# Start-up rework: the layer-3 weight contraction moves to the tensor engine, and initial loads, zero fills, first H banks and start-up semaphores are split

A Trainium2 kernel in raw Bass, reviewed for correctness before it was run.

## The reference

~~~python
import numpy as np
import jax
import jax.numpy as jnp
def _softmax(x, axis=-1):
    return jax.nn.softmax(x, axis=axis)
def _gelu(x):
    return jax.nn.gelu(x, approximate=True)
def _silu(x):
    return jax.nn.silu(x)
def _sigmoid(x):
    return jax.nn.sigmoid(x)
def _layernorm(x, axis=-1, eps=1e-05):
    m = jnp.mean(x, axis=axis, keepdims=True)
    v = jnp.var(x, axis=axis, keepdims=True)
    return (x - m) / jnp.sqrt(v + eps)
def _scatter_add(tgt, idx, src, axis=0):
    return tgt.at[idx].add(src)
def _segment_sum(src, seg, n):
    return jax.ops.segment_sum(src, seg, n)
kernel_name = 'mk_rec_standalone_d1_rec_r8_4ff927'
def setup_inputs(seed: int=0):
    np.random.seed(seed)
    _w = jnp.asarray
    def _rec_inputs():
        import jax
        import jax.numpy as jnp
        _rk = jax.random.key(seed)
        r_feature_emb = -0.000611745 + 1.00059 * jax.random.normal(jax.random.fold_in(_rk, 1), (512, 39, 64), jnp.float32)
        return r_feature_emb
    r_feature_emb = _rec_inputs()
    def _L0_rec_setup():
        import jax, jax.numpy as jnp
        import numpy as np
        B, F, D = (1024, 39, 64)
        UNITS = [64, 64, 64]
        key = jax.random.key(seed)
        ks = jax.random.split(key, 16)
        inp = {'feature_emb': jax.random.normal(ks[0], (B, F, D), dtype=jnp.float32)}
        for i in range(3):
            inp[f'gw{i + 1}'] = jax.random.normal(ks[1 + i], (D, D), dtype=jnp.float32) * (1.0 / np.sqrt(D))
            inp[f'gb{i + 1}'] = jnp.zeros((D,), dtype=jnp.float32)
        m_prev = F
        for i, u in enumerate(UNITS):
            fan_in = F * m_prev
            inp[f'cw{i + 1}'] = jax.random.normal(ks[5 + i], (u, F, m_prev), dtype=jnp.float32) * (1.0 / np.sqrt(fan_in))
            inp[f'cb{i + 1}'] = jnp.zeros((u,), dtype=jnp.float32)
            m_prev = u
        inp['fcW'] = jax.random.normal(ks[9], (1, sum(UNITS)), dtype=jnp.float32) * (1.0 / np.sqrt(sum(UNITS)))
        inp['fcb'] = jnp.zeros((1,), dtype=jnp.float32)
        return inp
    _L0_rec_all = _L0_rec_setup()
    _L0_rec_in = {k: v for k, v in _L0_rec_all.items() if k in ('gw1', 'gb1', 'gw2', 'gb2', 'gw3', 'gb3', 'cw1', 'cb1', 'cw2', 'cb2', 'cw3', 'cb3', 'fcW', 'fcb')}
    del _L0_rec_all
    return {'r_feature_emb': r_feature_emb, 'L0_rec_gw1': _L0_rec_in['gw1'], 'L0_rec_gb1': _L0_rec_in['gb1'], 'L0_rec_gw2': _L0_rec_in['gw2'], 'L0_rec_gb2': _L0_rec_in['gb2'], 'L0_rec_gw3': _L0_rec_in['gw3'], 'L0_rec_gb3': _L0_rec_in['gb3'], 'L0_rec_cw1': _L0_rec_in['cw1'], 'L0_rec_cb1': _L0_rec_in['cb1'], 'L0_rec_cw2': _L0_rec_in['cw2'], 'L0_rec_cb2': _L0_rec_in['cb2'], 'L0_rec_cw3': _L0_rec_in['cw3'], 'L0_rec_cb3': _L0_rec_in['cb3'], 'L0_rec_fcW': _L0_rec_in['fcW'], 'L0_rec_fcb': _L0_rec_in['fcb']}
def reference(r_feature_emb, L0_rec_gw1, L0_rec_gb1, L0_rec_gw2, L0_rec_gb2, L0_rec_gw3, L0_rec_gb3, L0_rec_cw1, L0_rec_cb1, L0_rec_cw2, L0_rec_cb2, L0_rec_cw3, L0_rec_cb3, L0_rec_fcW, L0_rec_fcb):
    import jax
    import jax.numpy as jnp
    def _L0_rec_ref(feature_emb, gw1, gb1, gw2, gb2, gw3, gb3, cw1, cb1, cw2, cb2, cw3, cb3, fcW, fcb):
        import jax, jax.numpy as jnp
        import numpy as np
        B, F, D = (1024, 39, 64)
        UNITS = [64, 64, 64]
        X0 = feature_emb
        X = X0
        layers = [(gw1, gb1, cw1, cb1), (gw2, gb2, cw2, cb2), (gw3, gb3, cw3, cb3)]
        pools = []
        for gw, gb, cw, cb in layers:
            H = jnp.einsum('bhd,de->bhe', X0, gw) + gb
            Xn = jnp.einsum('bhd,bmd,ohm->bod', H, X, cw) + cb[None, :, None]
            pools.append(Xn.sum(axis=-1))
            X = Xn
        rep = jnp.concatenate(pools, axis=-1)
        return rep @ fcW.T + fcb
    y = _L0_rec_ref(r_feature_emb, L0_rec_gw1, L0_rec_gb1, L0_rec_gw2, L0_rec_gb2, L0_rec_gw3, L0_rec_gb3, L0_rec_cw1, L0_rec_cb1, L0_rec_cw2, L0_rec_cb2, L0_rec_cw3, L0_rec_cb3, L0_rec_fcW, L0_rec_fcb)
    return y
_drawn_inputs = setup_inputs
def setup_inputs(seed=0):
    import zlib
    import numpy as np
    out = dict(_drawn_inputs(seed))
    spreads = {'L0_rec_gb1': (0.0, 0.1),
     'L0_rec_gb2': (0.0, 0.1),
     'L0_rec_gb3': (0.0, 0.1),
     'L0_rec_cb1': (0.0, 0.1),
     'L0_rec_cb2': (0.0, 0.1),
     'L0_rec_cb3': (0.0, 0.1)}
    factors = {}
    for name, (base, spread) in spreads.items():
        noise = np.random.default_rng([zlib.crc32(name.encode()), seed]).standard_normal(out[name].shape)
        drawn = base * np.exp(spread * noise) if base else spread * noise
        out[name] = jnp.asarray(drawn.astype(out[name].dtype))
    for name, factor in factors.items():
        out[name] = (out[name] * factor).astype(out[name].dtype)
    return out
~~~

## The kernel before

This version passed the check below.

~~~python
from contextlib import ExitStack
import numpy as np
import concourse.bass as bass
from concourse import mybir
F32 = mybir.dt.float32
F32R = mybir.dt.float32r
ALU = mybir.AluOpType
ACT = mybir.ActivationFunctionType
AX_X = mybir.AxisListType.X
B, F, D = 512, 39, 64
O = 64
SIDE_B = 8
N = SIDE_B * D
PAIRS = B // (2 * SIDE_B)
U1, V1 = 6, 20
J1, I1 = -(-F // V1), -(-F // U1)
GROUPS = ((0, 4), (4, 3))
GROUP = 4
U2, V2 = 8, 16
J2, I2 = -(-F // U2), O // V2
K1, K2 = U1 * V1, U2 * V2
REST = 64
KH = REST + F
POOL_TILES = 2
UNITS1, UNITS2 = len(GROUPS) * J1, J2
ORDER = [(1, 0), (1, 1), (2, 0), (1, 2), (2, 1), (2, 2), (1, 3), (2, 3), (2, 4)]
UNITS = len(ORDER)
T_X2 = 1
T_G = 2
T_H = 3
T_X1 = UNITS - 1
T_SPREAD = 0
T_W3 = 3
T_LAST1 = ORDER.index((1, UNITS1 - 1))
QUARTERS = 4
QB = SIDE_B // QUARTERS
SPREADS = 2 * I2
BUFS = 3
assert UNITS % BUFS == 0 and UNITS1 + UNITS2 == UNITS
def tiles_of(layer, number):
    if layer == 2:
        return number, 0, I2
    group, j = divmod(number, J1)
    return j, *GROUPS[group]
class Step:
    def __init__(self, n, static, trip=0):
        self.n, self.static, self.trip = n, static, trip
        self.has1 = static < PAIRS
        self.has2 = static >= 1
        self.has_h = static + 1 < PAIRS
        self.t_h = T_H if static else 0
        self.slots = [t for t, (layer, _) in enumerate(ORDER) if (layer == 1 and self.has1) or (layer == 2 and self.has2)]
        self.before = 0 if static == 0 else (n - 1) * UNITS + UNITS1
        self.before_static = 0 if static == 0 else (static - 1) * UNITS + UNITS1
    def unit(self, t):
        k = self.slots.index(t)
        return (*ORDER[t], self.before + k, self.before_static + k)
def side_ahead(step, following, t, sides):
    units, side = divmod(sides, 2)
    k = step.slots.index(t) + units
    if k < len(step.slots):
        return step, step.unit(step.slots[k]), side
    if following is None:
        return None
    return following, following.unit(following.slots[k - len(step.slots)]), side
def steps_of(eng, run, last=PAIRS):
    first = 2
    for n in range(first):
        run(Step(n, n), Step(n + 1, n + 1))
    trips = (PAIRS - 1 - first) // BUFS
    with eng.Fori(0, trips) as trip:
        for k in range(BUFS):
            n = first + k
            run(Step(trip * BUFS + n, n, trip), Step(trip * BUFS + n + 1, n + 1, trip))
    for n in range(first + trips * BUFS, last + 1):
        run(Step(n, n), Step(n + 1, n + 1) if n < last else None)
def wait(eng, sem, value):
    if not isinstance(value, int) or value > 0:
        eng.wait_ge(sem, value)
def cin_kernel(nc, x0t, x0h, gw, c1_in, c2_in, cw3, fc3, cols, rows, sel_in, out):
    with ExitStack() as ctx:
        def sb(name, shape, dt=F32):
            return ctx.enter_context(nc.sbuf_tensor(name, shape, dt))
        def sem(name):
            return ctx.enter_context(nc.semaphore(name))
        x0t_sb = sb("x0t_sb", [D + 1, BUFS, 2 * SIDE_B * F])
        x0rep = sb("x0rep", [K1, BUFS, GROUP, 2 * N])
        gw_sb = sb("gw_sb", [D + 1, 3 * D])
        c1 = sb("c1", [K1, J1, I1, O])
        c2 = sb("c2", [K2, J2, I2, O])
        w3 = sb("w3", [KH, 2 * O])
        fc3_sb = sb("fc3_sb", [KH, O])
        cols_sb = sb("cols_sb", [128, 7])
        rows_sb = sb("rows_sb", [2, 2 * O + 1])
        sel_raw = sb("sel_raw", [128, J1 * K1 + J2 * K2 + I2 * K2])
        sel = sb("sel", [128, J1 * K1 + J2 * K2 + I2 * K2], F32R)
        hsplit = sb("hsplit", [128, BUFS, 2, 2, N], F32R)
        h3 = sb("h3", [KH, BUFS, N])
        x1split = sb("x1split", [128, 2, N], F32R)
        x1rep = sb("x1rep", [K2, 2, I2, N])
        hpool = sb("hpool", [K2, BUFS, N])
        prod = sb("prod", [128, BUFS, 2, I2, N])
        g_sb = sb("g_sb", [128, N])
        x2g = sb("x2g", [128, N])
        x1sum = sb("x1sum", [128, PAIRS * SIDE_B])
        ysum = sb("ysum", [128, PAIRS * SIDE_B])
        x1tot = sb("x1tot", [128, PAIRS * SIDE_B])
        cb1d = sb("cb1d", [128, 1])
        const_row = sb("const_row", [2, O])
        const_y = sb("const_y", [2, 2])
        y_sb = sb("y_sb", [2, PAIRS * SIDE_B])
        ps = ctx.enter_context(nc.psum_tensor("ps", [128, 8, N], F32))
        acc1, acc2, misc, g_bank = ps[:, 3, :], ps[:, 4, :], (ps[:, 5, :], ps[:, 6, :], ps[:, 7, :]), ps[:, 7, :]
        cb1, cb2, fc2 = cols_sb[:, 0:1], cols_sb[:, 1:2], cols_sb[:, 2:3]
        fc1_sides, one_sides = cols_sb[:, 3:5], cols_sb[:, 5:7]
        sel1 = sel[:, 0:J1 * K1].rearrange("k (j p) -> k j p", j=J1)
        sel2 = sel[:, J1 * K1:J1 * K1 + J2 * K2].rearrange("k (j p) -> k j p", j=J2)
        sel_x = sel[:, J1 * K1 + J2 * K2:].rearrange("k (i p) -> k i p", i=I2)
        weights_in = sem("weights_in")
        constants_in = sem("constants_in")
        w3_in = sem("w3_in")
        x0t_in = [sem(f"x0t_in{k}") for k in range(BUFS)]
        x0rep_in = [sem(f"x0rep_in{k}") for k in range(BUFS)]
        zeros_done = sem("zeros_done")
        sel_done = sem("sel_done")
        w3_mult = sem("w3_mult")
        w3_done = sem("w3_done")
        h_made = sem("h_made")
        h_head = sem("h_head")
        h_rest = sem("h_rest")
        spread = sem("spread")
        hpool_copied = sem("hpool_copied")
        multiplied = sem("multiplied")
        pool_multiplied = sem("pool_multiplied")
        contracted = sem("contracted")
        x1_head = sem("x1_head")
        x1_rest = sem("x1_rest")
        x1_spread = sem("x1_spread")
        x1_copied = sem("x1_copied")
        g_made = sem("g_made")
        g_copied = sem("g_copied")
        x2_taken = sem("x2_taken")
        sums_done = sem("sums_done")
        prep = sem("prep")
        y_made = sem("y_made")
        y_done = sem("y_done")
        y_out = sem("y_out")
        def rep_bank(u, side):
            return ps[:, (2 * u + side) % BUFS, :]
        def w3_stage():
            return x1rep[0:KH, :, :, :].rearrange("p s i n -> p (s i n)").rearrange("p (m o) -> p m o", o=O)
        def x0_group(eng, step, number, side):
            group, j = divmod(number, J1)
            g = len(GROUPS) * step.static + group
            if j == 0:
                eng.wait_ge(x0rep_in[g % BUFS], (step.trip * len(GROUPS) + g // BUFS + 1) * (16 * U1))
            return x0rep[:, g % BUFS, 0:GROUPS[group][1], side * N:(side + 1) * N]
        block = ctx.enter_context(nc.Block())
        @block.sync
        def _(sp):
            def unit_number(n, t):
                return t if isinstance(n, int) and n == 0 else (n - 1) * UNITS + UNITS1 + t
            def load_x0t(m, buf, reused):
                if reused:
                    sp.wait_ge(h_made, (m - BUFS + 1) * QUARTERS)
                sp.dma_start(x0t_sb[0:D, buf, :], x0t[:, bass.ds(m * (2 * SIDE_B * F), 2 * SIDE_B * F)]).then_inc(x0t_in[buf], 16)
            def load_group(m, group, buf, last_reader):
                if last_reader is not None:
                    sp.wait_ge(multiplied, 2 * (last_reader + 1))
                    sp.wait_ge(pool_multiplied, last_reader + 1)
                i0, tiles = GROUPS[group]
                for u in range(U1):
                    rows_ = x0h.rearrange("(i u) n -> u i n", u=U1)[u, i0:i0 + tiles, bass.ds(m * (2 * N), 2 * N)]
                    sp.dma_start(x0rep[u * V1:(u + 1) * V1, buf, 0:tiles, :],
                                 rows_.unsqueeze(0).to_broadcast([V1, tiles, 2 * N])).then_inc(x0rep_in[buf], 16)
            def load_pair(m, static):
                load_x0t(m, static % BUFS, static >= BUFS)
                if static == 2:
                    before0, before1 = unit_number(0, UNITS1 - 1), unit_number(1, 1)
                else:
                    before0, before1 = unit_number(m - 2, T_LAST1), unit_number(m - 1, 1)
                load_group(m, 0, 2 * static % BUFS, before0)
                load_group(m, 1, (2 * static + 1) % BUFS, before1)
            sp.dma_start(gw_sb[:, :], gw[:, :]).then_inc(weights_in, 16)
            sp.dma_start(sel_raw[:, :], sel_in[:, :]).then_inc(weights_in, 16)
            load_x0t(0, 0, False)
            load_x0t(1, 1, False)
            load_group(0, 0, 0, None)
            sp.dma_start(c1[:, :, :, :].rearrange("p j i o -> p (j i o)"), c1_in[:, :]).then_inc(constants_in, 16)
            sp.dma_start(cols_sb[:, :], cols[:, :]).then_inc(constants_in, 16)
            sp.dma_start(c2[:, :, :, :].rearrange("p j i o -> p (j i o)"), c2_in[:, :]).then_inc(constants_in, 16)
            sp.dma_start(rows_sb[:, :], rows[:, :]).then_inc(constants_in, 16)
            cw3_to = x1rep[:, :, :, :].rearrange("p s i n -> p (s i n)")
            sp.dma_start(cw3_to[0:F, :], cw3[:, :]).then_inc(w3_in, 16)
            sp.dma_start(cw3_to[F:REST, :], cw3[0:REST - F, :]).then_inc(w3_in, 16)
            sp.dma_start(cw3_to[REST:KH, :], cw3[:, :]).then_inc(w3_in, 16)
            sp.dma_start(fc3_sb[:, :], fc3[:, :].to_broadcast([KH, O])).then_inc(w3_in, 16)
            load_group(0, 1, 1, None)
            load_group(1, 0, 2, None)
            load_group(1, 1, 0, unit_number(0, 1))
            load_pair(2, 2)
            trips = (PAIRS - 3) // BUFS
            with sp.Fori(0, trips) as trip:
                for k in range(BUFS):
                    load_pair(trip * BUFS + 3 + k, 3 + k)
            for m in range(3 + trips * BUFS, PAIRS):
                load_pair(m, m)
            sp.wait_ge(y_done, 1)
            sp.dma_start(out.rearrange("(n s b) o -> s n (b o)", s=2, b=SIDE_B),
                         y_sb[:, :].rearrange("s (n b) -> s n b", b=SIDE_B)).then_inc(y_out, 16)
            sp.wait_ge(y_out, 16)
        @block.tensor
        def _(pe):
            def make_h(q, buf, uses):
                if q == 0:
                    pe.wait_ge(x0t_in[buf], uses * 16)
                bank = misc[q % 2]
                for b in range(QB):
                    for side in range(2):
                        row = side * SIDE_B + q * QB + b
                        last = nc.tensor.matmul(bank[side * REST:side * REST + F, b * 3 * D:(b + 1) * 3 * D],
                                                x0t_sb[:, buf, row * F:(row + 1) * F], gw_sb[:, :], start=True, stop=True)
                last.then_inc(h_made, 1)
            def spread_h(step, unit, side):
                layer, number, u, us = unit
                pair_static = step.static if layer == 1 else step.static - 1
                if layer == 1 and number == 0 and side == 0:
                    pe.wait_ge(h_rest, (step.n + 1) * QUARTERS)
                wait(pe, multiplied, 2 * u + side - BUFS + 1)
                j, k = tiles_of(layer, number)[0], (K1, K2)[layer - 1]
                lhs = (sel1, sel2)[layer - 1][0:KH, j, :]
                nc.tensor.matmul(rep_bank(us, side)[0:k, :], lhs, hsplit[0:KH, pair_static % BUFS, side, layer - 1, :],
                                 start=True, stop=True).then_inc(spread, 1)
            def spread_x1(k):
                side, i = divmod(k, I2)
                nc.tensor.matmul(misc[k % 3][:, :], sel_x[:, i, :], x1split[:, side, :], start=True, stop=True).then_inc(x1_spread, 1)
            def before_spread_x1(k, step):
                n = step.n
                if k >= 3:
                    pe.wait_ge(x1_copied, (n - 1) * SPREADS + k - 2)
                elif k == 2:
                    wait(pe, g_copied, n - 1)
                elif step.static < PAIRS:
                    pe.wait_ge(h_rest, n * QUARTERS + QUARTERS - 1 + k)
                else:
                    pe.wait_ge(x1_copied, (n - 1) * SPREADS)
            def contract(step, t, between):
                layer, number, u, us = step.unit(t)
                j, i0, tiles = tiles_of(layer, number)
                acc, c, k, units = (acc1, c1, K1, UNITS1) if layer == 1 else (acc2, c2, K2, UNITS2)
                if number == 0:
                    if layer == 1:
                        wait(pe, x1_rest, step.n)
                    else:
                        wait(pe, x2_taken, step.n - 1)
                pe.wait_ge(multiplied, 2 * (u + 1))
                for i in range(tiles):
                    if i == tiles - POOL_TILES:
                        pe.wait_ge(pool_multiplied, u + 1)
                    for side in range(2):
                        last = nc.tensor.matmul(acc[side * O:(side + 1) * O, :], c[:, j, i0 + i, :], prod[0:k, us % BUFS, side, i, :],
                                                start=(number == 0 and i == 0), stop=(number == units - 1 and i == tiles - 1))
                    if i == tiles - 1:
                        last.then_inc(contracted, 1)
                    if between:
                        between(i)
            def run(step, following):
                n = step.n
                def spread_two(i):
                    if i == 0:
                        pe.wait_ge(x1_rest, n)
                    for k in (2 * i, 2 * i + 1):
                        before_spread_x1(k, step)
                        spread_x1(k)
                def spread_ahead(t):
                    for sides in (BUFS, BUFS + 1):
                        found = side_ahead(step, following, t, sides)
                        if found:
                            spread_h(*found)
                for t in range(UNITS):
                    present = t in step.slots
                    if present and step.static > 0:
                        spread_ahead(t)
                    if t == T_G and step.has2:
                        if step.static == 1:
                            pe.wait_ge(w3_done, 1)
                        pe.wait_ge(x1_copied, n * SPREADS)
                        nc.tensor.matmul(g_bank, w3[:, :], h3[0:KH, (step.static - 1) % BUFS, :],
                                         start=True, stop=True).then_inc(g_made, 1)
                    if step.t_h <= t < step.t_h + QUARTERS and step.has_h:
                        q = t - step.t_h
                        if q < 2:
                            wait(pe, x1_copied, n * SPREADS)
                        else:
                            pe.wait_ge(h_rest, (n + 1) * QUARTERS + q - 1)
                        m = step.static + 1
                        make_h(q, m % BUFS, step.trip + m // BUFS + 1)
                    if present and step.static == 0:
                        spread_ahead(t)
                    if t == T_SPREAD and step.has2 and not present:
                        for i in range(I2):
                            spread_two(i)
                    elif present:
                        contract(step, t, spread_two if t == T_SPREAD and step.has2 else None)
            pe.wait_ge(weights_in, 32)
            pe.wait_ge(zeros_done, 4)
            for q in range(QUARTERS):
                if q >= 2:
                    pe.wait_ge(h_rest, q - 1)
                make_h(q, 0, 1)
            pe.wait_ge(sel_done, 1)
            pe.wait_ge(h_rest, QUARTERS)
            first = Step(0, 0)
            for side in range(BUFS):
                spread_h(first, first.unit(side // 2), side % 2)
            pe.wait_ge(constants_in, 64)
            steps_of(pe, run)
            pe.wait_ge(sums_done, 1)
            nc.tensor.matmul(misc[1][0:2, 0:PAIRS * SIDE_B], one_sides, ysum[:, :], start=True, stop=False)
            nc.tensor.matmul(misc[1][0:2, 0:PAIRS * SIDE_B], fc1_sides, x1tot[:, :], start=False, stop=True).then_inc(y_made, 1)
        @block.scalar
        def _(act):
            def heads(q, m, buf):
                act.wait_ge(h_made, m * QUARTERS + q + 1)
                cut = slice(q * QB * D, (q + 1) * QB * D)
                for side in range(2):
                    rows_ = slice(side * REST, side * REST + F)
                    src = misc[q % 2][rows_, 0:QB * 3 * D].rearrange("h (b l e) -> h b l e", b=QB, l=3)
                    dst = hsplit[rows_, buf, side, :, cut].rearrange("h l (b e) -> h b l e", b=QB)
                    nc.scalar.copy(dst, src[:, :, 0:2, :])
                    last = nc.scalar.copy(h3[rows_, buf, cut].rearrange("h (b e) -> h b e", b=QB), src[:, :, 2, :])
                last.then_inc(h_head, 1)
            def copy_for_pool(step, unit):
                layer, number, u, us = unit
                k = (K1, K2)[layer - 1]
                act.wait_ge(spread, 2 * (u + 1))
                wait(act, pool_multiplied, u - BUFS + 1)
                nc.scalar.copy(hpool[0:k, us % BUFS, :], rep_bank(us, 1)[0:k, :]).then_inc(hpool_copied, 1)
            def run(step, following):
                n = step.n
                for t in range(UNITS):
                    if t in step.slots:
                        found = side_ahead(step, following, t, BUFS)
                        if found:
                            copy_for_pool(*found[0:2])
                    if t == T_G and step.has2:
                        act.wait_ge(g_made, n)
                        wait(act, x2_taken, n - 1)
                        nc.scalar.activation(g_sb[:, :], g_bank, ACT.Identity, bias=fc2).then_inc(g_copied, 1)
                    if step.t_h <= t < step.t_h + QUARTERS and step.has_h:
                        heads(t - step.t_h, n + 1, (step.static + 1) % BUFS)
                    if t == T_LAST1 and step.has1:
                        act.wait_ge(contracted, step.unit(T_LAST1)[2] + 1)
                        for side in range(2):
                            half = slice(side * O, (side + 1) * O)
                            last = nc.scalar.activation(x1split[half, side, :], acc1[half, :], ACT.Identity, bias=cb1[half, :])
                        last.then_inc(x1_head, 1)
                    if t == T_SPREAD and step.has2:
                        if step.static == 1:
                            act.wait_ge(w3_done, 1)
                        for k in range(SPREADS):
                            side, i = divmod(k, I2)
                            act.wait_ge(x1_spread, (n - 1) * SPREADS + k + 1)
                            nc.scalar.copy(x1rep[:, side, i, :], misc[k % 3][:, :]).then_inc(x1_copied, 1)
            act.wait_ge(zeros_done, 4)
            for q in range(QUARTERS):
                heads(q, 0, 0)
            first = Step(0, 0)
            copy_for_pool(first, first.unit(0))
            act.wait_ge(constants_in, 64)
            steps_of(act, run)
        @block.vector
        def _(dve):
            def rests(q, m, buf):
                dve.wait_ge(h_head, m * QUARTERS + q + 1)
                cut = slice(q * QB * D, (q + 1) * QB * D)
                for side in range(2):
                    here, there = slice(side * REST, side * REST + F), slice((1 - side) * REST, (1 - side) * REST + F)
                    src = misc[q % 2][here, 0:QB * 3 * D].rearrange("h (b l e) -> h b l e", b=QB, l=3)
                    head = hsplit[here, buf, side, :, cut].bitcast(F32).rearrange("h l (b e) -> h b l e", b=QB)
                    rest = hsplit[there, buf, side, :, cut].rearrange("h l (b e) -> h b l e", b=QB)
                    last = nc.vector.tensor_tensor(out=rest, in0=src[:, :, 0:2, :], in1=head, op=ALU.subtract)
                last.then_inc(h_rest, 1)
            def multiply(step, t):
                layer, number, u, us = step.unit(t)
                j, i0, tiles = tiles_of(layer, number)
                k = (K1, K2)[layer - 1]
                if number == 0 and layer == 2:
                    dve.wait_ge(x1_copied, step.n * SPREADS)
                wait(dve, contracted, u - BUFS + 1)
                for side in range(2):
                    own = tiles - side * POOL_TILES
                    dve.wait_ge(spread, 2 * u + side + 1)
                    if layer == 1:
                        x = x0_group(dve, step, number, side)[:, 0:own, :]
                    else:
                        x = x1rep[:, side, 0:own, :]
                    if side == 1:
                        dve.wait_ge(hpool_copied, u + 1)
                    h = rep_bank(us, side)[0:k, :].unsqueeze(1).to_broadcast([k, own, N])
                    nc.vector.tensor_tensor(out=prod[0:k, us % BUFS, side, 0:own, :], in0=h, in1=x, op=ALU.mult).then_inc(multiplied, 1)
            def by_row(ap):
                return ap.rearrange("p (b e) -> p b e", e=D)
            def take_x1(step):
                n = step.n
                dve.wait_ge(x1_head, n + 1)
                nc.vector.tensor_reduce(x1sum[:, bass.ds(n * SIDE_B, SIDE_B)], by_row(acc1), AX_X, ALU.add)
                for side in range(2):
                    here, there = slice(side * O, (side + 1) * O), slice((1 - side) * O, (2 - side) * O)
                    last = nc.vector.scalar_tensor_tensor(out=x1split[there, side, :], in0=acc1[here, :], scalar=cb1[here, :],
                                                          in1=x1split[here, side, :].bitcast(F32), op0=ALU.add, op1=ALU.subtract)
                last.then_inc(x1_rest, 1)
            def take_x2(m, end_of_units):
                dve.wait_ge(contracted, end_of_units)
                dve.wait_ge(g_copied, m + 1)
                nc.vector.scalar_tensor_tensor(out=x2g[:, :], in0=acc2[:, :], scalar=cb2, in1=g_sb[:, :],
                                               op0=ALU.add, op1=ALU.mult).then_inc(x2_taken, 1)
                dve.wait_ge(x2_taken, m + 1)
                nc.vector.tensor_reduce(ysum[:, bass.ds(m * SIDE_B, SIDE_B)], by_row(x2g[:, :]), AX_X, ALU.add).then_inc(prep, 1)
            def run(step, following):
                for t in range(UNITS):
                    if t in step.slots:
                        multiply(step, t)
                    if step.static == 0 and t == T_W3:
                        dve.wait_ge(w3_mult, 1)
                        for side in range(2):
                            rows_ = slice(side * REST, side * REST + F)
                            last = nc.vector.tensor_reduce(w3[rows_, side * O:(side + 1) * O], w3_stage()[rows_], AX_X, ALU.add)
                        last.then_inc(w3_done, 1)
                    if t == T_X2 and step.static >= 2:
                        take_x2(step.n - 2, step.before)
                    if step.t_h < t <= step.t_h + QUARTERS and step.has_h:
                        rests(t - 1 - step.t_h, step.n + 1, (step.static + 1) % BUFS)
                    if t == T_X1 and step.has1:
                        take_x1(step)
            nc.vector.memset(x0t_sb[D:D + 1, :, :].rearrange("p k n -> p (k n)"), 1.0).then_inc(zeros_done, 1)
            nc.vector.memset(hsplit[:, :, :, :, :].rearrange("p k s l n -> p (k s l n)").bitcast(F32), 0.0).then_inc(zeros_done, 1)
            nc.vector.memset(h3[:, :, :].rearrange("p k n -> p (k n)"), 0.0).then_inc(zeros_done, 1)
            nc.vector.memset(w3[:, :], 0.0).then_inc(zeros_done, 1)
            dve.wait_ge(weights_in, 32)
            nc.vector.tensor_copy(sel[:, :], sel_raw[:, :]).then_inc(sel_done, 1)
            dve.wait_ge(zeros_done, 4)
            for q in range(QUARTERS):
                rests(q, 0, 0)
            dve.wait_ge(constants_in, 64)
            nc.vector.tensor_tensor(out=const_row[:, :], in0=rows_sb[:, 0:O], in1=rows_sb[:, O:2 * O], op=ALU.mult).then_inc(sel_done, 1)
            dve.wait_ge(sel_done, 2)
            nc.vector.tensor_reduce(const_y[:, 0:1], const_row[:, :], AX_X, ALU.add).then_inc(sel_done, 1)
            dve.wait_ge(sel_done, 3)
            nc.vector.tensor_scalar(const_y[:, 1:2], const_y[:, 0:1], float(D), rows_sb[:, 2 * O:2 * O + 1], ALU.mult, ALU.add).then_inc(sel_done, 1)
            nc.vector.tensor_scalar(cb1d[:, :], cb1, float(D), None, ALU.mult).then_inc(sel_done, 1)
            steps_of(dve, run)
            last_step = Step(PAIRS, PAIRS)
            take_x2(PAIRS - 1, last_step.before + UNITS2)
            dve.wait_ge(sel_done, 5)
            dve.wait_ge(x1_rest, PAIRS)
            nc.vector.tensor_scalar(x1tot[:, :], x1sum[:, :], cb1d[:, :], None, ALU.add).then_inc(prep, 1)
            dve.wait_ge(prep, PAIRS + 1)
            nc.vector.tensor_copy(const_row[:, 0:1], const_y[:, 1:2]).then_inc(sums_done, 1)
            dve.wait_ge(y_made, 1)
            dve.wait_ge(sums_done, 1)
            nc.vector.tensor_scalar(y_sb[:, :], misc[1][0:2, 0:PAIRS * SIDE_B], const_row[:, 0:1], None, ALU.add).then_inc(y_done, 1)
        @block.gpsimd
        def _(pool):
            stage = w3_stage()
            pool.wait_ge(w3_in, 64)
            nc.gpsimd.tensor_tensor(out=stage, in0=stage, in1=fc3_sb[:, :].unsqueeze(1).to_broadcast([KH, O, O]),
                                    op=ALU.mult).then_inc(w3_mult, 1)
            def run(step, following):
                for t in step.slots:
                    layer, number, u, us = step.unit(t)
                    j, i0, tiles = tiles_of(layer, number)
                    k = (K1, K2)[layer - 1]
                    if layer == 1:
                        x = x0_group(pool, step, number, 1)
                    else:
                        if number == 0:
                            pool.wait_ge(x1_copied, step.n * SPREADS)
                        x = x1rep[:, 1, :, :]
                    wait(pool, contracted, u - BUFS + 1)
                    pool.wait_ge(hpool_copied, u + 1)
                    h = hpool[0:k, us % BUFS, :].unsqueeze(1).to_broadcast([k, POOL_TILES, N])
                    nc.gpsimd.tensor_tensor(out=prod[0:k, us % BUFS, 1, tiles - POOL_TILES:tiles, :], in0=h,
                                            in1=x[:, tiles - POOL_TILES:tiles, :], op=ALU.mult).then_inc(pool_multiplied, 1)
            steps_of(pool, run)
def kernel(**inputs):
    import concourse.bacc as bacc
    from concourse.bass_utils import run_bass_kernel_spmd
    p = {k: np.asarray(v) for k, v in inputs.items()}
    x0, fc = p["r_feature_emb"], p["L0_rec_fcW"]
    gw = np.concatenate([np.concatenate([p[f"L0_rec_gw{l}"], p[f"L0_rec_gb{l}"][None]], 0) for l in (1, 2, 3)], 1)
    w = p["L0_rec_cw1"].transpose(1, 2, 0)
    c1 = np.zeros((J1 * V1, I1 * U1, O), np.float32)
    c1[:F, :F] = w
    c1 = c1.reshape(J1, V1, I1, U1, O).transpose(3, 1, 0, 2, 4).reshape(K1, -1)
    x0h = np.zeros((I1 * U1, B * D), np.float32)
    x0h[:F] = x0.transpose(1, 0, 2).reshape(F, -1)
    c2 = np.zeros((J2 * U2, I2, V2, O), np.float32)
    c2[:F] = p["L0_rec_cw2"].transpose(1, 2, 0).reshape(F, I2, V2, O)
    c2 = c2.reshape(J2, U2, I2, V2, O).transpose(1, 3, 0, 2, 4).reshape(K2, -1)
    cw3 = p["L0_rec_cw3"].transpose(1, 2, 0).reshape(F, -1)
    cols = np.zeros((128, 7), np.float32)
    for side in range(2):
        half = slice(side * O, (side + 1) * O)
        cols[half, 0], cols[half, 1], cols[half, 2] = p["L0_rec_cb1"], p["L0_rec_cb2"], fc[0, O:2 * O]
        cols[half, 3 + side], cols[half, 5 + side] = fc[0, :O], 1.0
    rows = np.stack([np.concatenate([fc[0, 2 * O:], p["L0_rec_cb3"], p["L0_rec_fcb"]])] * 2)
    sel1, sel2, sel_x = (np.zeros((128, n, k), np.float32) for n, k in ((J1, K1), (J2, K2), (I2, K2)))
    for h in range(F):
        for row in (h, REST + h):
            sel1[row, h // V1, h % V1::V1] = 1.0
            sel2[row, h // U2, (h % U2) * V2:(h % U2 + 1) * V2] = 1.0
    for m in range(O):
        for row in (m, REST + m):
            sel_x[row, m // V2, m % V2::V2] = 1.0
    sel = np.concatenate([a.reshape(128, -1) for a in (sel1, sel2, sel_x)], 1)
    arrays = {
        "x0t": x0.transpose(2, 0, 1).reshape(D, -1), "x0h": x0h, "gw": gw, "c1": c1,
        "c2": c2, "cw3": cw3, "fc3": fc[:, 2 * O:], "cols": cols, "rows": rows, "sel": sel,
    }
    arrays = {k: np.ascontiguousarray(v) for k, v in arrays.items()}
    nc = bacc.Bacc("TRN2", target_bir_lowering=False, num_devices=1)
    args = [nc.dram_tensor(f"{k}_dram", a.shape, mybir.dt.from_np(a.dtype), kind="ExternalInput").ap() for k, a in arrays.items()]
    y = nc.dram_tensor("y_dram", (B, 1), F32, kind="ExternalOutput").ap()
    cin_kernel(nc, *args, y)
    result = run_bass_kernel_spmd(nc, [{f"{k}_dram": a for k, a in arrays.items()}], core_ids=[0])
    return result.results[0]["y_dram"]
~~~

## The change

The change shortens the prologue. The contraction of cw3 with the last third of fcW moves from GpSimd and VectorE to 39 one-column matmuls, followed by a matmul with an identity that turns the result and places it on both partition halves. The bias row of ones arrives with x0t by DMA, and the selector load and the zero fills are split so that the first H of pair 0 and its first three spreads do not wait for the rest. The four quarters of the first H get four separate PSUM banks, and an early ScalarE copy pulls its table load forward.

~~~diff
--- before.py
+++ after.py
@@ -29,10 +29,11 @@
 T_G = 2
 T_H = 3
 T_X1 = UNITS - 1
 T_SPREAD = 0
-T_W3 = 3
+T_W3 = (1, 3, 6)
 T_LAST1 = ORDER.index((1, UNITS1 - 1))
+SEL = J1 * K1 + J2 * K2 + I2 * K2
 QUARTERS = 4
 QB = SIDE_B // QUARTERS
 SPREADS = 2 * I2
 BUFS = 3
@@ -76,9 +77,9 @@
         run(Step(n, n), Step(n + 1, n + 1) if n < last else None)
 def wait(eng, sem, value):
     if not isinstance(value, int) or value > 0:
         eng.wait_ge(sem, value)
-def cin_kernel(nc, x0t, x0h, gw, c1_in, c2_in, cw3, fc3, cols, rows, sel_in, out):
+def cin_kernel(nc, x0t, x0h, gw, c1_in, c2_in, cw3, cols, rows, sel_in, out):
     with ExitStack() as ctx:
         def sb(name, shape, dt=F32):
             return ctx.enter_context(nc.sbuf_tensor(name, shape, dt))
         def sem(name):
@@ -88,13 +89,13 @@
         gw_sb = sb("gw_sb", [D + 1, 3 * D])
         c1 = sb("c1", [K1, J1, I1, O])
         c2 = sb("c2", [K2, J2, I2, O])
         w3 = sb("w3", [KH, 2 * O])
-        fc3_sb = sb("fc3_sb", [KH, O])
-        cols_sb = sb("cols_sb", [128, 7])
+        w3t = sb("w3t", [O, F])
+        cols_sb = sb("cols_sb", [128, 8])
         rows_sb = sb("rows_sb", [2, 2 * O + 1])
-        sel_raw = sb("sel_raw", [128, J1 * K1 + J2 * K2 + I2 * K2])
-        sel = sb("sel", [128, J1 * K1 + J2 * K2 + I2 * K2], F32R)
+        sel_raw = sb("sel_raw", [128, SEL + O])
+        sel = sb("sel", [128, SEL], F32R)
         hsplit = sb("hsplit", [128, BUFS, 2, 2, N], F32R)
         h3 = sb("h3", [KH, BUFS, N])
         x1split = sb("x1split", [128, 2, N], F32R)
         x1rep = sb("x1rep", [K2, 2, I2, N])
@@ -114,17 +115,23 @@
         cb1, cb2, fc2 = cols_sb[:, 0:1], cols_sb[:, 1:2], cols_sb[:, 2:3]
         fc1_sides, one_sides = cols_sb[:, 3:5], cols_sb[:, 5:7]
         sel1 = sel[:, 0:J1 * K1].rearrange("k (j p) -> k j p", j=J1)
         sel2 = sel[:, J1 * K1:J1 * K1 + J2 * K2].rearrange("k (j p) -> k j p", j=J2)
+        fc3, ident = cols_sb[0:O, 7:8], sel_raw[0:O, SEL:SEL + O]
         sel_x = sel[:, J1 * K1 + J2 * K2:].rearrange("k (i p) -> k i p", i=I2)
-        weights_in = sem("weights_in")
+        gw_in = sem("gw_in")
+        sel_in_1 = sem("sel_in_1")
+        sel_in_2 = sem("sel_in_2")
         constants_in = sem("constants_in")
         w3_in = sem("w3_in")
         x0t_in = [sem(f"x0t_in{k}") for k in range(BUFS)]
         x0rep_in = [sem(f"x0rep_in{k}") for k in range(BUFS)]
-        zeros_done = sem("zeros_done")
+        zeros_first = sem("zeros_first")
+        zeros_rest = sem("zeros_rest")
         sel_done = sem("sel_done")
-        w3_mult = sem("w3_mult")
+        w3_flat = sem("w3_flat")
+        w3_flat_copied = sem("w3_flat_copied")
+        w3_turned = sem("w3_turned")
         w3_done = sem("w3_done")
         h_made = sem("h_made")
         h_head = sem("h_head")
         h_rest = sem("h_rest")
@@ -140,16 +147,17 @@
         g_made = sem("g_made")
         g_copied = sem("g_copied")
         x2_taken = sem("x2_taken")
         sums_done = sem("sums_done")
+        tables_loaded = sem("tables_loaded")
+        const_steps = sem("const_steps")
         prep = sem("prep")
         y_made = sem("y_made")
         y_done = sem("y_done")
         y_out = sem("y_out")
         def rep_bank(u, side):
             return ps[:, (2 * u + side) % BUFS, :]
-        def w3_stage():
-            return x1rep[0:KH, :, :, :].rearrange("p s i n -> p (s i n)").rearrange("p (m o) -> p m o", o=O)
+        first_banks = (*misc, acc2)
         def x0_group(eng, step, number, side):
             group, j = divmod(number, J1)
             g = len(GROUPS) * step.static + group
             if j == 0:
@@ -162,9 +170,9 @@
                 return t if isinstance(n, int) and n == 0 else (n - 1) * UNITS + UNITS1 + t
             def load_x0t(m, buf, reused):
                 if reused:
                     sp.wait_ge(h_made, (m - BUFS + 1) * QUARTERS)
-                sp.dma_start(x0t_sb[0:D, buf, :], x0t[:, bass.ds(m * (2 * SIDE_B * F), 2 * SIDE_B * F)]).then_inc(x0t_in[buf], 16)
+                sp.dma_start(x0t_sb[:, buf, :], x0t[:, bass.ds(m * (2 * SIDE_B * F), 2 * SIDE_B * F)]).then_inc(x0t_in[buf], 16)
             def load_group(m, group, buf, last_reader):
                 if last_reader is not None:
                     sp.wait_ge(multiplied, 2 * (last_reader + 1))
                     sp.wait_ge(pool_multiplied, last_reader + 1)
@@ -180,22 +188,20 @@
                 else:
                     before0, before1 = unit_number(m - 2, T_LAST1), unit_number(m - 1, 1)
                 load_group(m, 0, 2 * static % BUFS, before0)
                 load_group(m, 1, (2 * static + 1) % BUFS, before1)
-            sp.dma_start(gw_sb[:, :], gw[:, :]).then_inc(weights_in, 16)
-            sp.dma_start(sel_raw[:, :], sel_in[:, :]).then_inc(weights_in, 16)
+            sp.dma_start(gw_sb[:, :], gw[:, :]).then_inc(gw_in, 16)
             load_x0t(0, 0, False)
+            first = J1 * K1
+            sp.dma_start(sel_raw[:, 0:first], sel_in[:, 0:first]).then_inc(sel_in_1, 16)
+            load_group(0, 0, 0, None)
+            sp.dma_start(sel_raw[:, first:], sel_in[:, first:]).then_inc(sel_in_2, 16)
             load_x0t(1, 1, False)
-            load_group(0, 0, 0, None)
             sp.dma_start(c1[:, :, :, :].rearrange("p j i o -> p (j i o)"), c1_in[:, :]).then_inc(constants_in, 16)
             sp.dma_start(cols_sb[:, :], cols[:, :]).then_inc(constants_in, 16)
             sp.dma_start(c2[:, :, :, :].rearrange("p j i o -> p (j i o)"), c2_in[:, :]).then_inc(constants_in, 16)
             sp.dma_start(rows_sb[:, :], rows[:, :]).then_inc(constants_in, 16)
-            cw3_to = x1rep[:, :, :, :].rearrange("p s i n -> p (s i n)")
-            sp.dma_start(cw3_to[0:F, :], cw3[:, :]).then_inc(w3_in, 16)
-            sp.dma_start(cw3_to[F:REST, :], cw3[0:REST - F, :]).then_inc(w3_in, 16)
-            sp.dma_start(cw3_to[REST:KH, :], cw3[:, :]).then_inc(w3_in, 16)
-            sp.dma_start(fc3_sb[:, :], fc3[:, :].to_broadcast([KH, O])).then_inc(w3_in, 16)
+            sp.dma_start(x1rep[0:O, :, :, :].rearrange("p s i n -> p (s i n)")[:, 0:F * O], cw3[:, :]).then_inc(w3_in, 16)
             load_group(0, 1, 1, None)
             load_group(1, 0, 2, None)
             load_group(1, 1, 0, unit_number(0, 1))
             load_pair(2, 2)
@@ -210,12 +216,11 @@
                          y_sb[:, :].rearrange("s (n b) -> s n b", b=SIDE_B)).then_inc(y_out, 16)
             sp.wait_ge(y_out, 16)
         @block.tensor
         def _(pe):
-            def make_h(q, buf, uses):
+            def make_h(q, bank, buf, uses):
                 if q == 0:
                     pe.wait_ge(x0t_in[buf], uses * 16)
-                bank = misc[q % 2]
                 for b in range(QB):
                     for side in range(2):
                         row = side * SIDE_B + q * QB + b
                         last = nc.tensor.matmul(bank[side * REST:side * REST + F, b * 3 * D:(b + 1) * 3 * D],
@@ -263,8 +268,20 @@
                     if i == tiles - 1:
                         last.then_inc(contracted, 1)
                     if between:
                         between(i)
+            def make_w3(t):
+                if t == T_W3[0]:
+                    pe.wait_ge(w3_in, 16)
+                    cw3_rows = x1rep[0:O, :, :, :].rearrange("p s i n -> p (s i n)")
+                    for h in range(F):
+                        last = nc.tensor.matmul(acc2[0:O, h:h + 1], cw3_rows[:, h * O:(h + 1) * O], fc3, start=True, stop=True)
+                    last.then_inc(w3_flat, 1)
+                elif t == T_W3[1]:
+                    pe.wait_ge(w3_flat_copied, 1)
+                    for side in range(2):
+                        last = nc.tensor.matmul(acc2[side * REST:side * REST + F, O:2 * O], w3t[:, :], ident, start=True, stop=True)
+                    last.then_inc(w3_turned, 1)
             def run(step, following):
                 n = step.n
                 def spread_two(i):
                     if i == 0:
@@ -293,40 +310,40 @@
                             wait(pe, x1_copied, n * SPREADS)
                         else:
                             pe.wait_ge(h_rest, (n + 1) * QUARTERS + q - 1)
                         m = step.static + 1
-                        make_h(q, m % BUFS, step.trip + m // BUFS + 1)
+                        make_h(q, misc[q % 2], m % BUFS, step.trip + m // BUFS + 1)
                     if present and step.static == 0:
                         spread_ahead(t)
                     if t == T_SPREAD and step.has2 and not present:
                         for i in range(I2):
                             spread_two(i)
                     elif present:
                         contract(step, t, spread_two if t == T_SPREAD and step.has2 else None)
-            pe.wait_ge(weights_in, 32)
-            pe.wait_ge(zeros_done, 4)
+                    if step.static == 0:
+                        make_w3(t)
+            pe.wait_ge(gw_in, 16)
             for q in range(QUARTERS):
-                if q >= 2:
-                    pe.wait_ge(h_rest, q - 1)
-                make_h(q, 0, 1)
+                make_h(q, first_banks[q], 0, 1)
             pe.wait_ge(sel_done, 1)
-            pe.wait_ge(h_rest, QUARTERS)
             first = Step(0, 0)
             for side in range(BUFS):
                 spread_h(first, first.unit(side // 2), side % 2)
+            pe.wait_ge(sel_done, 2)
+            pe.wait_ge(zeros_rest, 2)
             pe.wait_ge(constants_in, 64)
             steps_of(pe, run)
             pe.wait_ge(sums_done, 1)
             nc.tensor.matmul(misc[1][0:2, 0:PAIRS * SIDE_B], one_sides, ysum[:, :], start=True, stop=False)
             nc.tensor.matmul(misc[1][0:2, 0:PAIRS * SIDE_B], fc1_sides, x1tot[:, :], start=False, stop=True).then_inc(y_made, 1)
         @block.scalar
         def _(act):
-            def heads(q, m, buf):
+            def heads(q, bank, m, buf):
                 act.wait_ge(h_made, m * QUARTERS + q + 1)
                 cut = slice(q * QB * D, (q + 1) * QB * D)
                 for side in range(2):
                     rows_ = slice(side * REST, side * REST + F)
-                    src = misc[q % 2][rows_, 0:QB * 3 * D].rearrange("h (b l e) -> h b l e", b=QB, l=3)
+                    src = bank[rows_, 0:QB * 3 * D].rearrange("h (b l e) -> h b l e", b=QB, l=3)
                     dst = hsplit[rows_, buf, side, :, cut].rearrange("h l (b e) -> h b l e", b=QB)
                     nc.scalar.copy(dst, src[:, :, 0:2, :])
                     last = nc.scalar.copy(h3[rows_, buf, cut].rearrange("h (b e) -> h b e", b=QB), src[:, :, 2, :])
                 last.then_inc(h_head, 1)
@@ -347,37 +364,40 @@
                         act.wait_ge(g_made, n)
                         wait(act, x2_taken, n - 1)
                         nc.scalar.activation(g_sb[:, :], g_bank, ACT.Identity, bias=fc2).then_inc(g_copied, 1)
                     if step.t_h <= t < step.t_h + QUARTERS and step.has_h:
-                        heads(t - step.t_h, n + 1, (step.static + 1) % BUFS)
+                        heads(t - step.t_h, misc[(t - step.t_h) % 2], n + 1, (step.static + 1) % BUFS)
                     if t == T_LAST1 and step.has1:
                         act.wait_ge(contracted, step.unit(T_LAST1)[2] + 1)
                         for side in range(2):
                             half = slice(side * O, (side + 1) * O)
                             last = nc.scalar.activation(x1split[half, side, :], acc1[half, :], ACT.Identity, bias=cb1[half, :])
                         last.then_inc(x1_head, 1)
                     if t == T_SPREAD and step.has2:
                         if step.static == 1:
-                            act.wait_ge(w3_done, 1)
+                            act.wait_ge(w3_flat, 1)
                         for k in range(SPREADS):
                             side, i = divmod(k, I2)
                             act.wait_ge(x1_spread, (n - 1) * SPREADS + k + 1)
                             nc.scalar.copy(x1rep[:, side, i, :], misc[k % 3][:, :]).then_inc(x1_copied, 1)
-            act.wait_ge(zeros_done, 4)
+            act.wait_ge(zeros_first, 1)
+            nc.scalar.copy(x2g[0:1, 0:1], w3[0:1, 0:1]).then_inc(tables_loaded, 1)
+            act.wait_ge(zeros_first, 3)
             for q in range(QUARTERS):
-                heads(q, 0, 0)
+                heads(q, first_banks[q], 0, 0)
+            act.wait_ge(zeros_rest, 2)
             first = Step(0, 0)
             copy_for_pool(first, first.unit(0))
             act.wait_ge(constants_in, 64)
             steps_of(act, run)
         @block.vector
         def _(dve):
-            def rests(q, m, buf):
+            def rests(q, bank, m, buf):
                 dve.wait_ge(h_head, m * QUARTERS + q + 1)
                 cut = slice(q * QB * D, (q + 1) * QB * D)
                 for side in range(2):
                     here, there = slice(side * REST, side * REST + F), slice((1 - side) * REST, (1 - side) * REST + F)
-                    src = misc[q % 2][here, 0:QB * 3 * D].rearrange("h (b l e) -> h b l e", b=QB, l=3)
+                    src = bank[here, 0:QB * 3 * D].rearrange("h (b l e) -> h b l e", b=QB, l=3)
                     head = hsplit[here, buf, side, :, cut].bitcast(F32).rearrange("h l (b e) -> h b l e", b=QB)
                     rest = hsplit[there, buf, side, :, cut].rearrange("h l (b e) -> h b l e", b=QB)
                     last = nc.vector.tensor_tensor(out=rest, in0=src[:, :, 0:2, :], in1=head, op=ALU.subtract)
                 last.then_inc(h_rest, 1)
@@ -420,40 +440,45 @@
             def run(step, following):
                 for t in range(UNITS):
                     if t in step.slots:
                         multiply(step, t)
-                    if step.static == 0 and t == T_W3:
-                        dve.wait_ge(w3_mult, 1)
+                    if step.static == 0 and t == T_W3[1]:
+                        dve.wait_ge(w3_flat, 1)
+                        nc.vector.tensor_copy(w3t[:, :], acc2[0:O, 0:F]).then_inc(w3_flat_copied, 1)
+                    if step.static == 0 and t == T_W3[2]:
+                        dve.wait_ge(w3_turned, 1)
                         for side in range(2):
                             rows_ = slice(side * REST, side * REST + F)
-                            last = nc.vector.tensor_reduce(w3[rows_, side * O:(side + 1) * O], w3_stage()[rows_], AX_X, ALU.add)
+                            last = nc.vector.tensor_copy(w3[rows_, side * O:(side + 1) * O], acc2[rows_, O:2 * O])
                         last.then_inc(w3_done, 1)
                     if t == T_X2 and step.static >= 2:
                         take_x2(step.n - 2, step.before)
                     if step.t_h < t <= step.t_h + QUARTERS and step.has_h:
-                        rests(t - 1 - step.t_h, step.n + 1, (step.static + 1) % BUFS)
+                        rests(t - 1 - step.t_h, misc[(t - 1 - step.t_h) % 2], step.n + 1, (step.static + 1) % BUFS)
                     if t == T_X1 and step.has1:
                         take_x1(step)
-            nc.vector.memset(x0t_sb[D:D + 1, :, :].rearrange("p k n -> p (k n)"), 1.0).then_inc(zeros_done, 1)
-            nc.vector.memset(hsplit[:, :, :, :, :].rearrange("p k s l n -> p (k s l n)").bitcast(F32), 0.0).then_inc(zeros_done, 1)
-            nc.vector.memset(h3[:, :, :].rearrange("p k n -> p (k n)"), 0.0).then_inc(zeros_done, 1)
-            nc.vector.memset(w3[:, :], 0.0).then_inc(zeros_done, 1)
-            dve.wait_ge(weights_in, 32)
-            nc.vector.tensor_copy(sel[:, :], sel_raw[:, :]).then_inc(sel_done, 1)
-            dve.wait_ge(zeros_done, 4)
+            nc.vector.memset(w3[:, :], 0.0).then_inc(zeros_first, 1)
+            nc.vector.memset(hsplit[:, 0, :, :, :].rearrange("p s l n -> p (s l n)").bitcast(F32), 0.0).then_inc(zeros_first, 1)
+            nc.vector.memset(h3[:, 0, :], 0.0).then_inc(zeros_first, 1)
+            dve.wait_ge(sel_in_1, 16)
+            nc.vector.tensor_copy(sel[:, 0:J1 * K1], sel_raw[:, 0:J1 * K1]).then_inc(sel_done, 1)
+            dve.wait_ge(zeros_first, 3)
             for q in range(QUARTERS):
-                rests(q, 0, 0)
+                rests(q, first_banks[q], 0, 0)
+            dve.wait_ge(sel_in_2, 16)
+            nc.vector.tensor_copy(sel[:, J1 * K1:], sel_raw[:, J1 * K1:SEL]).then_inc(sel_done, 1)
+            dve.wait_ge(zeros_rest, 2)
             dve.wait_ge(constants_in, 64)
-            nc.vector.tensor_tensor(out=const_row[:, :], in0=rows_sb[:, 0:O], in1=rows_sb[:, O:2 * O], op=ALU.mult).then_inc(sel_done, 1)
-            dve.wait_ge(sel_done, 2)
-            nc.vector.tensor_reduce(const_y[:, 0:1], const_row[:, :], AX_X, ALU.add).then_inc(sel_done, 1)
-            dve.wait_ge(sel_done, 3)
-            nc.vector.tensor_scalar(const_y[:, 1:2], const_y[:, 0:1], float(D), rows_sb[:, 2 * O:2 * O + 1], ALU.mult, ALU.add).then_inc(sel_done, 1)
-            nc.vector.tensor_scalar(cb1d[:, :], cb1, float(D), None, ALU.mult).then_inc(sel_done, 1)
+            nc.vector.tensor_tensor(out=const_row[:, :], in0=rows_sb[:, 0:O], in1=rows_sb[:, O:2 * O], op=ALU.mult).then_inc(const_steps, 1)
+            dve.wait_ge(const_steps, 1)
+            nc.vector.tensor_reduce(const_y[:, 0:1], const_row[:, :], AX_X, ALU.add).then_inc(const_steps, 1)
+            dve.wait_ge(const_steps, 2)
+            nc.vector.tensor_scalar(const_y[:, 1:2], const_y[:, 0:1], float(D), rows_sb[:, 2 * O:2 * O + 1], ALU.mult, ALU.add).then_inc(const_steps, 1)
+            nc.vector.tensor_scalar(cb1d[:, :], cb1, float(D), None, ALU.mult).then_inc(const_steps, 1)
             steps_of(dve, run)
             last_step = Step(PAIRS, PAIRS)
             take_x2(PAIRS - 1, last_step.before + UNITS2)
-            dve.wait_ge(sel_done, 5)
+            dve.wait_ge(const_steps, 4)
             dve.wait_ge(x1_rest, PAIRS)
             nc.vector.tensor_scalar(x1tot[:, :], x1sum[:, :], cb1d[:, :], None, ALU.add).then_inc(prep, 1)
             dve.wait_ge(prep, PAIRS + 1)
             nc.vector.tensor_copy(const_row[:, 0:1], const_y[:, 1:2]).then_inc(sums_done, 1)
@@ -461,12 +486,10 @@
             dve.wait_ge(sums_done, 1)
             nc.vector.tensor_scalar(y_sb[:, :], misc[1][0:2, 0:PAIRS * SIDE_B], const_row[:, 0:1], None, ALU.add).then_inc(y_done, 1)
         @block.gpsimd
         def _(pool):
-            stage = w3_stage()
-            pool.wait_ge(w3_in, 64)
-            nc.gpsimd.tensor_tensor(out=stage, in0=stage, in1=fc3_sb[:, :].unsqueeze(1).to_broadcast([KH, O, O]),
-                                    op=ALU.mult).then_inc(w3_mult, 1)
+            nc.gpsimd.memset(hsplit[:, 1:BUFS, :, :, :].rearrange("p k s l n -> p (k s l n)").bitcast(F32), 0.0).then_inc(zeros_rest, 1)
+            nc.gpsimd.memset(h3[:, 1:BUFS, :].rearrange("p k n -> p (k n)"), 0.0).then_inc(zeros_rest, 1)
             def run(step, following):
                 for t in step.slots:
                     layer, number, u, us = step.unit(t)
                     j, i0, tiles = tiles_of(layer, number)
@@ -497,10 +520,10 @@
     x0h[:F] = x0.transpose(1, 0, 2).reshape(F, -1)
     c2 = np.zeros((J2 * U2, I2, V2, O), np.float32)
     c2[:F] = p["L0_rec_cw2"].transpose(1, 2, 0).reshape(F, I2, V2, O)
     c2 = c2.reshape(J2, U2, I2, V2, O).transpose(1, 3, 0, 2, 4).reshape(K2, -1)
-    cw3 = p["L0_rec_cw3"].transpose(1, 2, 0).reshape(F, -1)
-    cols = np.zeros((128, 7), np.float32)
+    cols = np.zeros((128, 8), np.float32)
+    cols[:O, 7] = fc[0, 2 * O:]
     for side in range(2):
         half = slice(side * O, (side + 1) * O)
         cols[half, 0], cols[half, 1], cols[half, 2] = p["L0_rec_cb1"], p["L0_rec_cb2"], fc[0, O:2 * O]
         cols[half, 3 + side], cols[half, 5 + side] = fc[0, :O], 1.0
@@ -512,12 +535,14 @@
             sel2[row, h // U2, (h % U2) * V2:(h % U2 + 1) * V2] = 1.0
     for m in range(O):
         for row in (m, REST + m):
             sel_x[row, m // V2, m % V2::V2] = 1.0
-    sel = np.concatenate([a.reshape(128, -1) for a in (sel1, sel2, sel_x)], 1)
+    sel = np.concatenate([a.reshape(128, -1) for a in (sel1, sel2, sel_x)] + [np.eye(128, O, dtype=np.float32)], 1)
+    x0t = np.ones((D + 1, B * F), np.float32)
+    x0t[:D] = x0.transpose(2, 0, 1).reshape(D, -1)
     arrays = {
-        "x0t": x0.transpose(2, 0, 1).reshape(D, -1), "x0h": x0h, "gw": gw, "c1": c1,
-        "c2": c2, "cw3": cw3, "fc3": fc[:, 2 * O:], "cols": cols, "rows": rows, "sel": sel,
+        "x0t": x0t, "x0h": x0h, "gw": gw, "c1": c1,
+        "c2": c2, "cw3": p["L0_rec_cw3"].reshape(O, -1), "cols": cols, "rows": rows, "sel": sel,
     }
     arrays = {k: np.ascontiguousarray(v) for k, v in arrays.items()}
     nc = bacc.Bacc("TRN2", target_bir_lowering=False, num_devices=1)
     args = [nc.dram_tensor(f"{k}_dram", a.shape, mybir.dt.from_np(a.dtype), kind="ExternalInput").ap() for k, a in arrays.items()]
~~~

## The check

The check is the build for the chip, then a run in the instruction-level simulator with its race detector on. The run must end, and the outputs must be finite and agree with the reference within bounds. The ways it can end:

A. it passes
B. a data race: two accesses to the same memory (SBUF, PSUM or DRAM) that nothing orders, a PSUM bank conflict among them
C. a semaphore race: a wait that different increments can meet, or an increment or clear that is not ordered with a wait and can change what the wait sees
D. deadlock or hang: instructions wait on each other for ever, whether the build finds the cycle, the simulator stops, or the run times out
E. NaN or inf turns up in an output or on the way
F. wrong values: finite, but they differ from the reference by more than the check allows
G. a read of memory that was never written or still holds another tile's data, or an access out of bounds
H. the build refuses the kernel: no space, an operand or instruction that the hardware rules do not allow, or a check of the builder such as low-precision accumulation
I. the chip stops the program with an error

## The review, before the run

**acc2 (bank 4), the place that deserves the least trust.** It now has three uses before layer 2.
- Quarter 3 of pair 0 is written through `first_banks = (*misc, acc2)`, then read by `heads` and `rests`.
- The explicit `pe.wait_ge(h_rest, QUARTERS)` is gone. However, the first `spread_h` has layer 1, number 0, side 0, so it waits `h_rest >= (0+1)*4`. Everything later on PE follows that, including `make_w3` and the reuse of banks 5 and 6 for pair 1.
- At t=1 PE writes columns 0..38. DVE copies them at t=3 after `w3_flat`. PE writes columns 64..127 only after `w3_flat_copied`, and DVE reads them at t=6 after `w3_turned`.
- Layer 2 first writes acc2 in step 1 at t=2. At that t the `T_G` branch runs before `contract` and waits `w3_done`.
- Every new matmul has `start=True` and accumulates nothing. Clearing bank 4's bits is therefore harmless, and acc1's open group is in bank 3.

**Deadlock in step 0.**
- PE at t=3 issues `make_h(3)`, then spreads unit 3 side 1 (multiplied >= 5), then step 1's unit 0 side 0 (h_rest >= 8 and multiplied >= 6). Only then come `contract` and `make_w3(3)`.
- DVE reaches h_rest 8 at its t=4. Before that it needs `w3_flat`, which PE produces at t=1 after `contract(1)` (multiplied >= 4, already supplied by DVE's t=1).
- ACT at t=3 needs spread >= 8, issued before PE's h_rest wait, and then supplies h_head 8.
- DVE waits `w3_turned` only at t=6, after multiplied reaches 8, so PE's t=6 spreads are not blocked. There is no cycle.

**x1rep as cw3 staging.** One DMA fills 39*64 = 2496 of 4096 columns on 64 partitions. PE waits `w3_in` 16. ACT overwrites x1rep in step 1 after `w3_flat`, which the last of 39 in-order matmuls increments. The old GpSimd use is gone.

**Zero fills.**
- Buffer 0 of hsplit and h3, and w3, are filled by DVE: three increments of `zeros_first`, waited at 3 by ACT and DVE before their writes.
- Buffers 1..2 are filled by GpSimd: two increments of `zeros_rest`, waited by ACT, DVE and PE before `steps_of`.
- Rows 39..63 are therefore still zero for the K=103 matmuls. The fills touch disjoint columns.

**Selectors and identity.**
- The first three spreads use only sel1 (columns 0..239) after `sel_done` 1. The rest follows `sel_done` 2.
- `ident` is sel_raw columns 1392..1455, loaded with `sel_in_2`. DVE waits on that DMA before its second increment, so PE is ordered through it.
- `fc3` arrives under `constants_in` 64, from four DMAs.

**Counts.** `const_steps` has four increments and waits of 1, 2 and 4, replacing sel_done 2, 3 and 5. `gw_in`, `sel_in_1`, `sel_in_2` and `w3_in` each have one DMA. Nothing waits on `tables_loaded`, which is harmless.

**Early ACT copy.** It reads w3[0,0] after that tile's memset, the first `zeros_first` increment. DVE's later writes to w3 and x2g follow later in-order ACT increments of h_head.

**x0t.** The array is now [65, B*F] with row 64 set to one, and the DMA covers all 65 partitions. Reuse is still held by `h_made`.

**Layout.** cw3 reshaped is [o, h*m]. The first matmul gives out[m,h] = sum_o cw3[o,h,m]*fc3[o], and the identity gives [h,m] at partitions 0 and 64. That matches the old w3 blocks.

**Build.** SBUF grows by about 160 bytes to roughly 189 KiB per partition, under the roughly 208 KiB the Trainium skill's SBUF page gives as usable. Each output fits one bank and starts at partition 0 or 64. The K=64 fp32 shapes, M=64 with N=1 and M=39 with N=64, look legal. The GpSimd fills touch only SBUF.

**Numerics.** All new arithmetic is fp32, and the identity matmul only moves values.

Chances: A 0.89, B 0.03, C 0.01, D 0.02, E 0.01, F 0.01, G 0.01, H 0.02, I 0.00.

Forecast: A.

## The result

The version passed the check.

## An earlier try

An earlier version of this change failed with a data race:

~~~text
RaceCondition: Single-core race (core 0)
WRITE(h3) without proper synchronization with prior op WRITE(h3) which is Pool instruction #6, but this WRITE is only synchronized with Pool instructions through #4.
Prior Instruction I-3910 :  PL Memset out=[dt.float32@h3_set:[[1536, 103], [1, 1536]]] mode=Const constant=0  update:S[zeros_rest]++1
Current Instruction I-2117 : ACT TensorCopy out=[dt.float32@h3_set:[[1536, 39], [1, 128]]] in=[dt.float32@ps_set+2688:[[4096, 39], [192, 2], [1, 64]]] 
~~~

From that version to this one:

~~~diff
--- before.py
+++ after.py
@@ -381,7 +381,7 @@
                             nc.scalar.copy(x1rep[:, side, i, :], misc[k % 3][:, :]).then_inc(x1_copied, 1)
             act.wait_ge(zeros_first, 1)
             nc.scalar.copy(x2g[0:1, 0:1], w3[0:1, 0:1]).then_inc(tables_loaded, 1)
-            act.wait_ge(zeros_first, 2)
+            act.wait_ge(zeros_first, 3)
             for q in range(QUARTERS):
                 heads(q, first_banks[q], 0, 0)
             act.wait_ge(zeros_rest, 2)
@@ -458,9 +458,10 @@
                         take_x1(step)
             nc.vector.memset(w3[:, :], 0.0).then_inc(zeros_first, 1)
             nc.vector.memset(hsplit[:, 0, :, :, :].rearrange("p s l n -> p (s l n)").bitcast(F32), 0.0).then_inc(zeros_first, 1)
+            nc.vector.memset(h3[:, 0, :], 0.0).then_inc(zeros_first, 1)
             dve.wait_ge(sel_in_1, 16)
             nc.vector.tensor_copy(sel[:, 0:J1 * K1], sel_raw[:, 0:J1 * K1]).then_inc(sel_done, 1)
-            dve.wait_ge(zeros_first, 2)
+            dve.wait_ge(zeros_first, 3)
             for q in range(QUARTERS):
                 rests(q, first_banks[q], 0, 0)
             dve.wait_ge(sel_in_2, 16)
@@ -487,7 +488,7 @@
         @block.gpsimd
         def _(pool):
             nc.gpsimd.memset(hsplit[:, 1:BUFS, :, :, :].rearrange("p k s l n -> p (k s l n)").bitcast(F32), 0.0).then_inc(zeros_rest, 1)
-            nc.gpsimd.memset(h3[:, :, :].rearrange("p k n -> p (k n)"), 0.0).then_inc(zeros_rest, 1)
+            nc.gpsimd.memset(h3[:, 1:BUFS, :].rearrange("p k n -> p (k n)"), 0.0).then_inc(zeros_rest, 1)
             def run(step, following):
                 for t in step.slots:
                     layer, number, u, us = step.unit(t)
~~~

## Why

**Zero fills against the first heads.** This is the one place where a run shows what breaks. In the earlier try, GpSimd cleared all three buffers of `h3` and signalled `zeros_rest`. ACT waited only `zeros_first` 2 before `heads(q, first_banks[q], 0, 0)`.

The race report names an ACT copy to `h3` at offset 0, 128 columns, read from `ps` at 2688. That is 5*512+128: bank 5, third layer, so quarter 0, side 0, buffer 0. The only such copy standing before `act.wait_ge(zeros_rest, 2)` is the prologue's. Nothing ordered it after the GpSimd fill, which could have wiped the fresh H values.

The passing version adds `nc.vector.memset(h3[:, 0, :], 0.0).then_inc(zeros_first, 1)` and raises both waits to 3. The GpSimd fill shrinks to `h3[:, 1:BUFS, :]`. Buffer 0 now belongs to the semaphore that ACT waits for before its first write. The heads first write buffers 1 and 2 in `steps_of`, after the `zeros_rest` waits.

The fill itself is needed. `h3[0:KH, ...]` is read over 103 rows, and heads write rows 0..38 and 64..102 only. Without it, rows 39..63 would be read without ever having been written (not run).

**acc2.** Quarter 3 of the first H now lies in bank 4. The explicit `pe.wait_ge(h_rest, QUARTERS)` was dropped, but the first `spread_h` has layer 1, number 0, side 0 and waits `(step.n + 1) * QUARTERS`, which is 4. Every later PE write to banks 4 to 7 follows that wait.

The flat columns 0..38, the copy to `w3t`, the turned columns 64..127 and the copies to `w3` are chained by `w3_flat`, `w3_flat_copied`, `w3_turned` and `w3_done`. Layer 2 first writes acc2 in step 1 at t=2, and the `T_G` branch at the same t waits `w3_done` first.

All the new matmuls have `start=True`. By the Trainium skill's page "PSUM — Partial Sum Buffer", that clears the bank's status bits but not its data, so the 39 single columns survive each other.

**No cycle in step 0.** PE issues the flat matmuls at t=1. At t=3 it spreads ahead and waits `h_rest` 8, and only then reaches `make_w3(3)`. DVE waits `w3_flat` at t=3, before the rests of t=3 and t=4 that bring `h_rest` to 8.

The flat matmuls stand earlier on PE than the `h_rest` wait, so DVE gets its signal. With `T_W3[0]` set to 3, PE would wait for those rests while DVE waited for `w3_flat`: a deadlock (not run). DVE waits `w3_turned` only at t=6, after its multiply.

**x1rep as staging.** PE waits `w3_in` 16 for the single cw3 DMA. ACT overwrites x1rep in step 1 after `act.wait_ge(w3_flat, 1)`, which the last of the 39 in-order matmuls raises.

**Selectors and counts.** The first spreads need only `sel1` and wait `sel_done` 1. The rest and `ident` follow `sel_done` 2, which DVE raises after `sel_in_2`. The constant chain has its own `const_steps`, with four increments and waits at 1, 2 and 4. Had that chain kept adding to `sel_done` with its old wait values, the extra selector copy would have shifted every count by one (not run).

**Values.** The flat matmul yields [m, h] from cw3 as [o, h*m], and the identity turns it to [h, m] at partitions 0 and 64. Swapped operands would yield [1, m] and [m, h], which do not match the shapes of the outputs as written (not run).

The evidence does not settle how much slack each order has. The earlier try isolates only the `h3` split; the rest stands on the code and one pass.

## On a chip

The pass shows order and values, not time: no trace shows that the prologue became shorter. The early ScalarE copy rests on the Trainium skill's page "ScalarE: Activation LUTs", which gives about 2.7 µs for a table switch and says that copy and identity are in every set. Nothing shown tells whether the numbers on a chip match the simulator's.

## The review in hindsight

The forecast was right. The deciding steps were finding that the dropped `h_rest` wait survives inside `spread_h`, and ordering PE, ACT and DVE through step 0, t=3, with real counts: `multiplied` 5 and 6, `h_rest` 8, spread 8. Those closed the two largest risks, bank 4 reuse and a cycle.

The zero fills were checked correctly: "three increments of `zeros_first`, waited at 3 by ACT and DVE before their writes". That is exactly what the earlier try lacked.

The pass does not test the ranking. The review gave acc2 the least trust, while the race shown, in an earlier try that the review did not have, was on `h3`, where two engines now share one tensor's fill. It did not spell out why buffer 0 cannot be left to `zeros_rest` as the waits stand: ACT's prologue heads write `h3` buffer 0 before `act.wait_ge(zeros_rest, 2)`.

## What to carry to other kernels

When an initial fill is split between engines, list for every buffer the first read or write after the fill on each engine, and check that it is ordered after the fill, by the semaphore of the engine that fills that buffer or by a chain of waits that starts from it. The earlier try split `hsplit` by buffer but left `h3` whole on the later semaphore, and that was a race. Move the fill and raise the wait counts together: here the third increment of `zeros_first` came with waits of 3.
